# A change to a kernel

A Trainium2 kernel in raw Bass. Each change is traced through the code before it is run; then its result is given, and at the end why.

## The inputs

From the reference program:

~~~python
kernel_name = 'mk_decoder_preln_d1_seqx_r2_47ac77'
~~~

The reference program's inputs, by name, type and shape:

~~~text
x: float32 [16, 224, 512]
ctx_1024: float32 [16, 750, 512]
mask_1x1xSxS2_fk1: float32 [1, 1, 224, 750]
L0_attn_norm_w: float32 [512]
L0_attn_W_in: float32 [512, 2048]
L0_attn_conv_w: float32 [1024, 4]
L0_attn_conv_b: float32 [1024]
L0_attn_W_x: float32 [1024, 96]
L0_attn_W_dt: float32 [64, 1024]
L0_attn_b_dt: float32 [1024]
L0_attn_A_log: float32 [1024, 16]
L0_attn_D: float32 [1024]
L0_attn_W_out: float32 [1024, 512]
L0_xattn_Wq: float32 [512, 512]
L0_xattn_bq: float32 [512]
L0_xattn_Wk: float32 [512, 512]
L0_xattn_bk: float32 [512]
L0_xattn_Wv: float32 [512, 512]
L0_xattn_bv: float32 [512]
L0_xattn_Wo: float32 [512, 512]
L0_xattn_bo: float32 [512]
L0_ffn_w1: float32 [2048, 512]
L0_ffn_b1: float32 [2048]
L0_ffn_w2: float32 [512, 2048]
L0_ffn_b2: float32 [512]
~~~

## The kernel

This version passes the check below. Parts that the changes do not touch are left out, as marked.

~~~python
from contextlib import ExitStack
import numpy as np
import concourse.bass as bass
from concourse import mybir
P = 128
F32 = mybir.dt.float32
F32R = mybir.dt.float32r
ALU = mybir.AluOpType
ACT = mybir.ActivationFunctionType
AX_X = mybir.AxisListType.X
BANK = 512
EPS = 1e-5
NEG_INF_SCALE = -1e9
LOG1P_SMALL = 2.0 ** -8
class Memory:
    def __init__(self, nc, stack, prefix):
        self.nc, self.stack, self.prefix = nc, stack, prefix
    def sbuf(self, name, shape, dtype=F32):
        return self.stack.enter_context(self.nc.sbuf_tensor(self.prefix + name, shape, dtype))
    def arena(self, name, shape):
        self.sbuf(name, shape)
        return self.nc.sbuf_base - int(np.prod(shape[1:])) * 4
    def inside(self, name, shape, start, dtype=F32):
        return self.nc.alloc_sbuf_tensor_at(self.prefix + name, shape, dtype, offset=start)
    def psum(self, name, shape):
        return self.stack.enter_context(self.nc.psum_tensor(self.prefix + name, shape, F32))
# ... lines 27 to 33 left out
class Steps:
    def __init__(self, engine, sem):
        self.engine, self.sem, self.count = engine, sem, 0
    def after(self, instruction):
        instruction.then_inc(self.sem, 1)
        self.count += 1
    def settle(self):
        self.engine.wait_ge(self.sem, self.count)
class Shared:
    def __init__(self, mem, D, F):
        start = mem.arena("shared", [P, D // P, F])
        row = 4 * F
        self.w_in = [mem.inside(f"w_in{i}", [P, D // P, 2 * P], start + i * row // 2) for i in range(2)]
        self.kv_out = [mem.inside(f"kv_out{i}", [P, D], start + (4 + i) * row // 4) for i in range(2)]
        self.piece = mem.inside("piece", [P, D], start + 6 * row // 4)
        self.small = start + 7 * row // 4
        self.wv = mem.inside("wv", [P, D // P, D], start + 2 * row)
        self.ctx = [mem.inside(f"ctx{i}", [P, D // P, 250], start + (6 + i) * row // 2) for i in range(2)]
# ... lines 52 to 76 stand in the diff
    engine = steps.engine
    steps.after(engine.tensor_tensor(tmp, guess, guess, ALU.mult))
    steps.settle()
    steps.after(engine.tensor_tensor(tmp, tmp, value, ALU.mult))
    steps.settle()
    steps.after(engine.tensor_scalar(tmp, tmp, -0.5, 1.5, ALU.mult, ALU.add))
    steps.settle()
    return engine.tensor_tensor(out, tmp, guess, ALU.mult)
def mamba_phase(nc, t, x1_dram, bc_dram, du_dram, k_dram, v_dram, wsum, ident, shared, early):
    B, L, D = t["x"].shape
    TT = L // 2
    KD = D // P
    DI = t["W_out"].shape[0]
    M = DI // P
    R = t["W_dt"].shape[0]
    N = bc_dram.shape[1] // 2
# ... lines 93 to 95 left out
    TAPS = t["conv_w"].shape[1]
# ... lines 97 to 100 left out
    SLOTS = G4 * M
# ... lines 102 to 105 left out
    XS = 4
    AHEAD = 5
    WINS = len(shared.w_in)
    KC = 125
    CHUNKS = t["ctxT"].shape[2] // KC
    WIDE = 2 * KC
# ... lines 112 to 114 left out
    OUTS = len(shared.kv_out)
    LAST = M - 2
    SCALE = float(D // 16) ** -0.5
    assert TT <= P and 2 * L <= BANK and R + 2 * N <= P and CHUNK <= 2 * BANK and R == 64 and DG == 32
    assert (B - 1) % ZS == 0 and (B - 1) % XS == XS - 1
    pe, act, dve, pool, sp = nc.tensor, nc.scalar, nc.vector, nc.gpsimd, nc.sync
    with ExitStack() as stack:
        mem = Memory(nc, stack, "a_")
# ... lines 123 to 126 left out
        w_x, w_dt, h, hT, conv, du = (early[name] for name in ("w_x", "w_dt", "h", "scan_hT", "conv", "du"))
# ... lines 128 to 135 left out
        xt = [*(early[f"scan_xt{i}"] for i in range(XS - 1)), mem.sbuf("xt3", [TT, 2, D])]
        stats = mem.sbuf("stats", [TT, 2, 6])
        mv = mem.sbuf("mv", [TT, 2, 2])
        squares = mem.sbuf("squares", [TT, 2, 2])
        mean = mem.sbuf("mean", [TT, 2])
        guess = mem.sbuf("guess", [TT, 2, 2])
# ... lines 142 to 156 left out
        S = mem.semaphores(
            "weights", "w_out_in", "w_in0", "w_in1", "w_kv_in", "ctx0", "ctx1",
            "kv_ps", "kv", "kv_out0", "kv_out1",
            "xin0", "xin1", "xin2", "xin3", "xout0", "xout1", "xout2", "xout3", "piece", "bc_stored",
            "bc0", "bc1", "du_out", "rep0", "rep1", "rep2",
            "a_exp", "const", "log_small", "squares", "guess", "gain", "h", "res", "hT_ps", "hT", "x_ps", "z_ps",
# ... lines 163 to 170 left out
        ALL = B * SLOTS
        slots = range(-68, ALL + 50)
# ... lines 173 to 201 left out
        first = (16, 17, 18, 22, 24, 26, 28, 30, 31)
        usual = (1, 3, 5, 12, 14, 18, 20, 22, 24, 26, 30)
        last_but_one = (1, 3, 5, 12, 13, 14, 15, 16, 17, 18, 19, 20, 21, 22, 23, 24, 26, 28, 29, 30)
        last = (-1, 1, 2, 3, 5, 6, 7, 12, 13, 14, 15, 16, 17, 18, 19, 20, 21, 22, 23, 24)
# ... lines 206 to 209 left out
        for n, slot in enumerate(kv_slot):
# ... lines 211 to 214 left out
        bank_of = {}
# ... lines 216 to 230 left out
            def take_bank(unit, sem, value):
                bank = bank_of[unit] = turn[0] % BANKS
                turn[0] += 1
                if freed[bank] is not None:
                    pe.wait_ge(*freed[bank])
                freed[bank] = (S[sem], value)
                return bank
# ... lines 238 to 542 left out
            steps = Steps(dve, S["dve_step"])
# ... lines 544 to 613 left out
                dve.tensor_scalar(early["mask"][:], early["mask"][:], NEG_INF_SCALE, None, ALU.mult)
                dve.wait_ge(S["next_bq"], 16)
                dve.tensor_scalar(early["bq"][:], early["bq"][:], SCALE, None, ALU.mult)
# ... lines 617 to 620 left out
                    e = dve.tensor_scalar(early["ln"][:, i, :], early["xt0"][:, i, :], early["mv"][:, i, 0:1],
                                          early["rstd"][:, i:i + 1], ALU.subtract, ALU.mult)
# ... lines 623 to 640 left out
                    dve.tensor_scalar(a_neg[:], a_neg[:], -1.0, None, ALU.mult).then_inc(S["const"], 1)
# ... lines 642 to 656 left out
            steps = Steps(pool, S["pool_step"])
# ... lines 658 to 711 left out
                pool.tensor_scalar(early["var_eps"][:], early["mv"][:, :, 1], EPS, None, ALU.add).then_inc(S["next_var"], 1)
# ... lines 713 to 841 left out
        scalar_program()
        vector_program()
# ... lines 844 to 861 stand in the diff
    KD = D // P
    HEADS = 16
    DH = D // HEADS
    GROUP = P // DH
    GROUPS = HEADS // GROUP
    SLOTS = HEADS
    KC = 125
    CHUNKS = KEYS // KC
    HALF = KEYS // 2
    PAIRS = CHUNKS // 2
    SCALE = float(DH) ** -0.5
    N_ALL = B * SLOTS
    assert KC * CHUNKS == KEYS and CHUNKS % 2 == 0 and 2 * L <= BANK
    pe, act, dve, pool, sp = nc.tensor, nc.scalar, nc.vector, nc.gpsimd, nc.sync
    with ExitStack() as stack:
        mem = Memory(nc, stack, "b_")
        wq, wo, bq, mask, ln, hT = (early[name] for name in ("wq", "wo", "bq", "mask", "ln", "hT"))
        bv = mem.sbuf("bv", [P, KD])
        bv_wide = mem.sbuf("bv_wide", [P, KD, TT])
        bo = mem.sbuf("bo", [P, D])
        stats1, mv1, var_eps, guess, tmp, rstd = (early[n] for n in ("stats", "mv", "var_eps", "guess", "tmp", "rstd"))
# ... lines 883 to 885 left out
        xt = [early["xt0"], mem.sbuf("xt1", [TT, 2, D])]
        stats = mem.sbuf("stats", [TT, 2, 6])
        sc = [mem.sbuf(f"sc{i}", [TT, GROUP, KEYS]) for i in range(2)]
        half_min = mem.sbuf("half_min", [TT, 2, GROUP])
        nmax = mem.sbuf("nmax", [TT, 2, GROUP])
        esum = mem.sbuf("esum", [TT, 2, HEADS])
        rsum = mem.sbuf("rsum", [TT, 2, GROUP])
        rwide = mem.sbuf("rwide", [TT, 2, GROUP, DH])
# ... lines 894 to 909 stand in the diff
        def pairs_of(tile):
            return tile // PAIRS, tile % PAIRS
        def place(m, pair):
            first = m % 2 * 2 * CHUNKS + 4 * pair
# ... lines 914 to 916 left out
        def tensor_program():
            freed = [None, None]
            count = [0]
            def take_bank(unit, sem, value):
                bank = bank_of[unit] = count[0] % 2
                count[0] += 1
                if freed[bank] is not None:
                    pe.wait_ge(*freed[bank])
                freed[bank] = (S[sem], value)
                return bank
            def signal(unit, instruction):
                unit_of[unit] = unit_of.get("last", 0) + 1
                unit_of["last"] = unit_of[unit]
                instruction.then_inc(S["unit"], 1)
# ... lines 931 to 989 left out
            def weigh_v(b, g):
# ... lines 991 to 1001 left out
                mm.then_inc(S["pv"], 1)
            def out_proj(b, i):
                bank = take_bank(("o", b, i), "x2", 2 * b + i + 1)
                pe.wait_ge(S["oT"], GROUPS * (b + 1))
                for g in range(GROUPS):
# ... lines 1007 to 1016 stand in the diff
                    transpose_p(slot - 2, 0)
                for b in range(B):
# ... lines 1019 to 1025 left out
                for b in range(B):
# ... lines 1027 to 1030 left out
                    if 6 <= at < 6 + SLOTS and (at - 6) % 4 == 0:
                        spread_sums(b * GROUPS + (at - 6) // 4)
                    if at == SLOTS + 4:
                        out_proj(b, 0)
                    if at == SLOTS + 7:
# ... lines 1036 to 1041 stand in the diff
                act.wait_ge(S["unit"], unit_of["q", b * GROUPS - 1, 0])
                act.activation(hT[:, 2 * part:2 * part + 2, :],
                               ups[:, bank_of["hT", b, part], 0:2 * L].rearrange("p (k l) -> p k l", k=2),
                               ACT.Copy).then_inc(S["hT"], 1)
# ... lines 1046 to 1050 left out
            def keep_q(G):
# ... lines 1052 to 1055 left out
                act.activation(q32[G % 2][:], ups[:, bank_of["q", G, 0], 0:L], ACT.Identity, bias=bq[:, g:g + 1],
                               scale=SCALE).then_inc(S["q32"], 1)
# ... lines 1058 to 1067 left out
            def keep_pT(m, pair):
# ... lines 1069 to 1072 left out
                act.activation(place(m, pair), transposed(tile), ACT.Copy).then_inc(S["pt_act"], 1)
            def keep_sums(G):
                act.wait_ge(S["unit"], unit_of["r", G, 0])
                if G:
                    act.wait_ge(S["oT"], G)
# ... lines 1078 to 1088 stand in the diff
                if ready and slot % 2 == 0:
                    exponential(2 * slot - 2)
# ... lines 1091 to 1094 left out
                for b in range(B):
                    at = slot - b * SLOTS
                    if at == -5 and b:
                        guess_rsqrt(b)
                    if at == -4 and b:
                        keep_hT(b, 0)
# ... lines 1101 to 1112 stand in the diff
                for i in range(2):
                    steps.after(dve.bn_stats(stats1[:, i, :], xt[b % 2][:, i, :]))
                steps.settle()
                if b >= 2:
                    dve.wait_ge(S["ln"], b - 1)
# ... lines 1118 to 1121 left out
            def normalise(b):
# ... lines 1123 to 1126 left out
                for i in range(2):
                    e = dve.tensor_scalar(ln[:, i, :], xt[b % 2][:, i, :], mv1[:, i, 0:1], rstd[:, i:i + 1],
                                          ALU.subtract, ALU.mult)
                e.then_inc(S["ln"], 1)
            def widen_bv():
                dve.wait_ge(S["bv_in"], 16)
# ... lines 1133 to 1139 stand in the diff
                cols = slice(half * HALF, (half + 1) * HALF)
                dve.wait_ge(S["s_ps"], n + 1)
# ... lines 1142 to 1145 left out
                for j in range(GROUP):
                    dve.tensor_tensor_reduce(
                        out=sc[block % 2][:, j, cols], in0=sps[0:TT, j, 0:HALF], in1=mask[:, block % 2, cols],
                        scale=-1.0, scalar=3.0e38, op0=ALU.add, op1=ALU.min,
# ... lines 1150 to 1176 left out
                dve.tensor_tensor(oT[b % 2][:, g, :], ups[:, bank_of["pv", G, 0], 0:L], rb[:],
                                  ALU.mult).then_inc(S["oT"], 1)
# ... lines 1179 to 1183 left out
            def row_stats(b):
                dve.wait_ge(S["x2"], 2 * (b + 1))
                if b:
                    dve.wait_ge(S["stats"], b)
                for i in range(2):
                    e = dve.bn_stats(stats[:, i, :], xt[b % 2][:, i, :])
                e.then_inc(S["x2_read"], 1)
                dve.wait_ge(S["x2_read"], b + 1)
# ... lines 1192 to 1201 stand in the diff
                    at = slot - b * SLOTS
                    if 7 <= at < 7 + SLOTS and (at - 7) % 4 == 0:
# ... lines 1204 to 1218 left out
                for b in range(B):
                    at = slot - b * SLOTS
                    if at == SLOTS + 4:
# ... lines 1222 to 1227 stand in the diff
                pool.wait_ge(S["stats1"], b)
                if b >= 2:
                    pool.wait_ge(S["row_guess"], b - 1)
                pool.tensor_scalar(var_eps[:], mv1[:, :, 1], EPS, None, ALU.add).then_inc(S["row_var"], 1)
                pool.wait_ge(S["row_guess"], b)
                pool.wait_ge(S["row_var"], b)
# ... lines 1234 to 1239 stand in the diff
                else:
                    pool.wait_ge(S["bo"], 1)
                for i in range(2):
                    e = pool.tensor_tensor(xt[b % 2][:, i, :], xt[b % 2][:, i, :], bo[0:TT, :], ALU.add)
                e.then_inc(S["res"], 1)
            for slot in slots:
                for b in range(B):
                    at = slot - b * SLOTS
                    if at == -6 and b:
# ... lines 1249 to 1254 stand in the diff
                    sp.wait_ge(S[f"xout{b % 2}"], 16 * (b // 2))
                    sp.wait_ge(S["x2_read"], b - 1)
                sp.dma_start(xt[b % 2][:], x1_dram[b].rearrange("(i p) d -> p i d", p=TT)).then_inc(S[f"xin{b % 2}"], 16)
            def load_k(b):
                if b >= 2:
                    sp.wait_ge(S["s_ps"], SLOTS * (b - 1))
                sp.dma_start(keys[b % 2][:], k_dram[b]).then_inc(S[f"k{b % 2}"], 16)
            def store_x2(b):
# ... lines 1263 to 1269 stand in the diff
                if b >= 2:
                    sp.wait_ge(S["pv"], GROUPS * (b - 1))
# ... lines 1272 to 1280 stand in the diff
                        load_k(b)
                    if at == -8 and b:
                        load_x1(b)
                    if at == -4 and b:
                        load_v(b)
# ... lines 1286 to 1303 stand in the diff
    STEPS = B * L // T
    KD = D // P
# ... lines 1306 to 1364 stand in the diff
                    for part in range(2):
                        mm = pe.matmul(fps[:, n % 3, 0:T], s1[:, k, f * P:(f + 1) * P], hT[c % 2][part][:, k, :],
                                       start=(k == 0 and part == 0), stop=(k == KD - 1 and part == 1))
                mm.then_inc(S["f_ps"], 1)
# ... lines 1369 to 1395 stand in the diff
                engine.wait_ge(S["o_tile"], TILES * (c + 1))
# ... lines 1397 to 1454 stand in the diff
                if n > LAG:
                    after_second(dve, n - LAG - 1)
                dve.tensor_copy(gT[n % (LAG + 1)][0][:], g32[n % 2][:]).then_inc(S["g_hi"], 1)
            def scale_out(c):
                for i in range(TILES):
                    m = c * TILES + i
                    dve.wait_ge(S["o_tile"], m + 1)
                    if m >= 2:
                        dve.wait_ge(S["sum"], m - 1)
                    dve.tensor_tensor(prod[m % 2][:], ops[:, i, :], alpha2_row[:],
                                      ALU.mult).then_inc(S["prod"], 1)
            for slot in slots:
                if 0 <= slot < ALL:
# ... lines 1468 to 1483 stand in the diff
            def split_g(n):
                hi, lo = gT[n % (LAG + 1)]
                pool.wait_ge(S["g_hi"], n + 1)
                pool.tensor_tensor(lo[:], g32[n % 2][:], hi[:].bitcast(F32), ALU.subtract).then_inc(S["g_lo"], 1)
            def add_out(c):
                pool.wait_ge(S["res"], c + 1)
                for i in range(TILES):
                    m = c * TILES + i
                    pool.wait_ge(S["prod"], m + 1)
                    pool.tensor_tensor(xt[c % 3][:, i, :], xt[c % 3][:, i, :], prod[m % 2][:],
                                       ALU.add).then_inc(S["sum"], 1)
            for slot in slots:
                if 0 <= slot < ALL:
# ... lines 1497 to 1503 stand in the diff
        def sync_program():
            def load_x2(c):
# ... lines 1506 to 1514 stand in the diff
                    if at == -12:
                        load_x2(c)
                    if at == FT + LAG - 1:
# ... lines 1518 to 1534 stand in the diff
    B, L, D = t["x"].shape
    TT = L // 2
    N = (t["W_x"].shape[1] - t["W_dt"].shape[0]) // 2
    F = t["w1"].shape[0]
    x1_dram = nc.dram_tensor("x1_scratch", (B, L, D), F32).ap()
    x2_dram = nc.dram_tensor("x2_scratch", (B, L, D), F32).ap()
    mv_dram = nc.dram_tensor("mv_scratch", (B, L, 2), F32).ap()
    bc_dram = nc.dram_tensor("bc_scratch", (B, 2 * N, L), F32).ap()
    du_dram = nc.dram_tensor("du_scratch", (B, P, t["W_out"].shape[0] // P, 2, L), F32).ap()
    k_dram = nc.dram_tensor("k_scratch", (B, P, D // P, t["ctxT"].shape[2]), F32).ap()
    v_dram = nc.dram_tensor("v_scratch", (B, t["ctxT"].shape[2], D), F32).ap()
    with ExitStack() as stack:
        mem = Memory(nc, stack, "")
        ident = mem.sbuf("ident", [P, P])
# ... lines 1549 to 1558 stand in the diff
    def columns(a):
        return np.asarray(a).reshape(-1, P).T
# ... lines 1561 to 1570 left out
    arrays = {"x": i["x"], "ctxT": i["ctx_1024"].transpose(0, 2, 1), "mask": i["mask_1x1xSxS2_fk1"][0, 0],
              "ident": np.eye(P, dtype=np.float32), "fold": np.tile(np.eye(32, dtype=np.float32), (4, 1)), **mamba, **xattn, **ffn}
# ... lines 1573 to 1580 left out
~~~

## The check

Each version is built for the chip and then run in the instruction-level simulator with its race detector on. The run must end, and the outputs must be finite and agree with the reference within bounds. A version can fail by a data race, a semaphore race, a deadlock, NaN or inf, wrong values, a read of memory that it has not written, or a refusal by the build. The simulator fills memory that was never written with NaN and refuses most reads of bytes that still belong to an earlier tile. The race detector takes semaphore waits and drains, with what follows from them, as order. Queue order serves between TensorE's matmuls and transposes, except in the row-tile case below; on another engine it does not order a compute instruction's write after an earlier compute instruction's read, whatever the distance. It also counts as data races, when nothing orders them, two engines on one PSUM bank and 32-partition quadrant, reads included; two matmuls from different row tiles of one tiling mode into one bank and quadrant; and two Pool instructions in which different Q7 cores both read or both write the same 16 partitions, the cores being counted from each operand's start partition. A wait on an engine's compute instruction covers its earlier compute instructions. Most reads of SBUF or PSUM bytes last written under another tensor's name are refused, padding included.

## Change 1, to the kernel above

~~~diff
--- before.py
+++ after.py
@@ -52,25 +52,35 @@
         self.beside_ctx = start + 4 * row - 96
         self.raw_1, self.s1 = mem.inside("raw_w1", [P, D // P, F], start), mem.inside("s1", [P, D // P, F], start, F32R)
 class Early:
-    def __init__(self, mem, L, D, DI, R, N, KEYS, KC=125):
-        TT, KD, M = L // 2, D // P, DI // P
+    def __init__(self, mem, L, D, DI, R, N, KEYS, F, KC=125):
+        TT, KD, M, FT = L // 2, D // P, DI // P, F // P
         scan = (("w_x", [P, M, R + 2 * N]), ("w_dt", [R + 1, DI]), ("h", [TT, 2, D]), ("scan_hT", [P, KD, L]),
                 ("conv", [P, M, L]), ("du", [P, M, 2, L]), ("zs1", [P, M, L]), ("zs2", [P, M, L]),
                 *((f"scan_xt{i}", [TT, 2, D]) for i in range(3)))
-        attention = (("keys0", [P, KD, KEYS]), ("wq", [P, KD, D]), ("mask", [TT, 2, KEYS]), ("xt0", [TT, 2, D]),
-                     ("ln", [TT, 2, D]), ("hT", [P, KD, L]), ("bq", [P, KD]), ("mv", [TT, 2, 2]), ("var_eps", [TT, 2]),
-                     ("guess", [TT, 2]), ("tmp", [TT, 2]), ("rstd", [TT, 2]), ("stats", [TT, 2, 6]),
-                     ("v0", [KC, KEYS // KC, D]), ("wo", [P, KD, D]))
+        attention = (("keys0", [P, KD, KEYS]), ("v0", [KC, KEYS // KC, D]), ("wq", [P, KD, D]), ("xt0", [TT, 2, D]),
+                     ("ln", [TT, 2, D]), ("hT", [P, KD, L]), ("mask", [TT, 2, KEYS]), ("bq", [P, KD]), ("mv", [TT, 2, 2]),
+                     ("var_eps", [TT, 2]), ("guess", [TT, 2]), ("tmp", [TT, 2]), ("rstd", [TT, 2]), ("stats", [TT, 2, 6]),
+                     ("wo", [P, KD, D]), ("b1", [P, FT]), ("alpha1", [P, FT]), ("b2", [P, D]), ("alpha2_row", [P, D]))
         def words(shape):
             return -(-int(np.prod(shape[1:])) // 8) * 8
         sizes = [sum(words(shape) for _, shape in group) for group in (scan, attention)]
-        self.start = mem.arena("early", [P, max(sizes)])
-        self.tiles = {}
+        start = mem.arena("early", [P, max(sizes)])
+        self.tiles, place = {}, {}
         for group in (scan, attention):
-            at = self.start
+            at = start
             for name, shape in group:
-                self.tiles[name] = mem.inside("early_" + name, shape, at)
+                self.tiles[name], place[name] = mem.inside("early_" + name, shape, at), at
                 at += 4 * words(shape)
+        row = 4 * D
+        assert 4 * KEYS * KD >= 5 * row and KEYS // KC >= 6 and place["wo"] + KD * row >= place["hT"] + 8 * row
+        for name, shape, at, dtype in (
+            ("x_0", [P, 4, D], place["keys0"], F32), ("x_1", [P, 4, D], place["hT"], F32),
+            ("x_2", [P, 4, D], place["hT"] + 4 * row, F32), ("rows", [P, 4, D], place["v0"], F32),
+            ("rowsT_hi", [P, KD, 4 * P], place["wq"], F32R), ("rowsT_lo", [P, KD, 4 * P], place["xt0"], F32R),
+            *((f"{name}_w2_{i}", [P, D], at, dtype) for name, dtype in (("raw", F32), ("sign", F32R))
+              for i, at in enumerate((place["keys0"] + 4 * row, place["v0"] + 4 * row, place["v0"] + 5 * row))),
+        ):
+            self.tiles[name] = mem.inside("early_" + name, shape, at, dtype)
     def __getitem__(self, name):
         return self.tiles[name]
 def newton_rsqrt(steps, out, guess, value, tmp):
@@ -844,18 +854,7 @@
         gpsimd_program()
         sync_program()
         mem.end()
-def rstd_of_rows(act, steps, mem, S, mv, rstd):
-    dve = steps.engine
-    rows, tiles, _ = mv.shape
-    var_eps, guess, tmp = (mem.sbuf(n, [rows, tiles]) for n in ("row_var", "row_guess", "row_tmp"))
-    dve.tensor_scalar(var_eps[:], mv[:, :, 1], EPS, None, ALU.add).then_inc(S["row_var"], 1)
-    act.wait_ge(S["row_var"], 1)
-    act.activation(guess[:], var_eps[:], ACT.Ln).then_inc(S["row_log"], 1)
-    act.wait_ge(S["row_log"], 1)
-    act.activation(guess[:], guess[:], ACT.Exp, scale=-0.5).then_inc(S["row_guess"], 1)
-    dve.wait_ge(S["row_guess"], 1)
-    newton_rsqrt(steps, rstd[:], guess[:], var_eps[:], tmp[:]).then_inc(S["rstd"], 1)
-def attention_phase(nc, t, x1_dram, x2_dram, k_dram, v_dram, mv_dram, mv2, ident, shared, early):
+def attention_phase(nc, t, x1_dram, x2_dram, k_dram, v_dram, mv_dram, mv2, row_mv, wsum, ident, shared, early, sps):
     B, D, KEYS = t["ctxT"].shape
     L = x1_dram.shape[1]
     TT = L // 2
@@ -894,16 +893,31 @@
         pT = [mem.sbuf(f"pT{i}", [KC, 2, GROUP * CHUNKS, TT]) for i in range(2)]
         rb = mem.sbuf("rb", [P, L])
         oT = [mem.sbuf(f"oT{i}", [P, GROUPS, L]) for i in range(2)]
-        sps = mem.psum("sps", [P, 4, BANK])
+        x2_var, x2_guess, x2_tmp = (mem.sbuf(name, [TT, 2]) for name in ("x2_var", "x2_guess", "x2_tmp"))
+        alpha2 = mem.sbuf("alpha2", [P, KD])
+        diag = mem.sbuf("diag", [P, KD, P])
+        ones = mem.sbuf("ones", [P, P])
+        last_w2 = mem.arena("last_w2", [P, D])
+        raw_w2 = [*(early[f"raw_w2_{i}"] for i in range(3)), mem.inside("raw_w2_3", [P, D], last_w2)]
+        s2 = [*(early[f"sign_w2_{i}"] for i in range(3)), mem.inside("sign_w2_3", [P, D], last_w2, F32R)]
+        alpha1, alpha2_row, b1, b2 = (early[name] for name in ("alpha1", "alpha2_row", "b1", "b2"))
+        rows_in, rows, rowsT = early["x_0"], early["rows"], (early["rowsT_hi"], early["rowsT_lo"])
+        F = t["w1"].shape[0]
+        FT = F // P
+        T = 4 * P
+        LAST = (B - 1) * SLOTS
+        ROWS_AT = (LAST + 13, LAST + 15, LAST + 16, LAST + 17)
         tps = mem.psum("tps", [P, 2, BANK])
         ups = mem.psum("ups", [P, 2, BANK])
         S = mem.semaphores(
-            "bv_in", "rows", "w1_in", "k0", "k1",
+            "bv_in", "bo_in", "w1_in", "k0", "k1",
             "xin0", "xin1", "xout0", "xout1", "stats1", "row_var", "row_log", "row_guess", "rstd",
             "ln", "res", "unit", "hT", "q32", "v0", "v1", "bv", "bo",
             "s_ps", "ttr", "nmax", "exp", "t_ps", "pt_act", "pt_dve",
-            "rwide", "rb", "pv", "oT", "x2", "x2_read", "stats", "stats_out", "dve_step", "pool_step")
-        slots = range(-6, B * SLOTS + SLOTS // 2 + 1)
+            "rwide", "rb", "pv", "oT", "x2", "x2_read", "stats", "stats_out", "dve_step", "pool_step",
+            "x2_var", "x2_log", "x2_guess", "x2_rstd", "biases", "const", "alpha2", "alpha2_row", "s1", "mv_in0", "mv_in1",
+            "rows_in", "w2_in", "w2", "rows", "rows_hi", "rows_lo", "f_ps")
+        slots = range(-6, B * SLOTS + SLOTS // 2 + 2)
         unit_of, bank_of = {}, {}
         def loads(b):
             return b // 2 + b % 2
@@ -1007,10 +1021,33 @@
                     mm = pe.matmul(ups[0:TT, bank, :], oT[b % 2][:, g, i * TT:(i + 1) * TT], wo[:, g, :],
                                    start=(g == 0), stop=(g == GROUPS - 1))
                 signal(("o", b, i), mm)
+            def spread_alpha():
+                bank = take_bank("alpha", "alpha2_row", 1)
+                pe.wait_ge(S["const"], KD + 1)
+                for k in range(KD):
+                    mm = pe.matmul(ups[:, bank, k * P:(k + 1) * P], ones[:], diag[:, k, :], start=True, stop=True)
+                signal("alpha", mm)
+            def transpose_rows(k):
+                bank = take_bank(("rows", k), "rows_lo", k + 1)
+                pe.wait_ge(S["rows"], 1)
+                for i in range(4):
+                    mm = pe.transpose(ups[:, bank, i * P:(i + 1) * P], rows[:, i, k * P:(k + 1) * P], ident[:])
+                signal(("rows", k), mm)
+            def hidden(f):
+                pe.wait_ge(S["s1"], KD)
+                pe.wait_ge(S["rows_lo"], KD)
+                pe.wait_ge(S["ttr"], GROUP * N_ALL)
+                for k in range(KD):
+                    for part in range(2):
+                        mm = pe.matmul(sps[:, f, 0:T], shared.s1[:, k, f * P:(f + 1) * P], rowsT[part][:, k, :],
+                                       start=(k == 0 and part == 0), stop=(k == KD - 1 and part == 1))
+                mm.then_inc(S["f_ps"], 1)
             for slot in slots:
                 before = 2 <= slot <= N_ALL + 1
                 if slot == 3:
                     value_bias()
+                if slot == 8:
+                    spread_alpha()
                 if 0 <= slot < N_ALL:
                     scores(slot)
                 if before:
@@ -1036,6 +1073,11 @@
                         out_proj(b, 1)
                 if before:
                     transpose_p(slot - 2, 2)
+                if slot in ROWS_AT:
+                    transpose_rows(ROWS_AT.index(slot))
+            for f in range(3):
+                hidden(f)
+            pe.wait_ge(S["f_ps"], 3)
         def scalar_program():
             def keep_hT(b, part):
                 act.wait_ge(S["unit"], unit_of["hT", b, part])
@@ -1078,11 +1120,25 @@
                 act.activation(rb[:], ups[:, bank_of["r", G, 0], 0:L], ACT.Copy).then_inc(S["rb"], 1)
             def sign_w1(k):
                 act.wait_ge(S["w1_in"], 16)
-                act.activation(shared.s1[:, k, :], shared.raw_1[:, k, :], ACT.Sign)
+                act.activation(shared.s1[:, k, :], shared.raw_1[:, k, :], ACT.Sign).then_inc(S["s1"], 1)
+            def sign_w2(i):
+                act.wait_ge(S["w2_in"], 16 * 4)
+                act.activation(s2[i][:], raw_w2[i][:], ACT.Sign).then_inc(S["w2"], 1)
+            def guess_rsqrt_x2(b):
+                act.wait_ge(S["x2_var"], b + 1)
+                act.activation(x2_guess[:], x2_var[:], ACT.Ln).then_inc(S["x2_log"], 1)
+                act.wait_ge(S["x2_log"], b + 1)
+                act.activation(x2_guess[:], x2_guess[:], ACT.Exp, scale=-0.5).then_inc(S["x2_guess"], 1)
+            def keep_rows(k):
+                act.wait_ge(S["unit"], unit_of["rows", k])
+                act.wait_ge(S["unit"], unit_of["q", B * GROUPS - 1, 0])
+                act.activation(rowsT[0][:, k, :], ups[:, bank_of["rows", k], :], ACT.Copy).then_inc(S["rows_hi"], 1)
             for slot in slots:
                 before = 2 <= slot <= N_ALL + 1
                 if slot - 3 * SLOTS in range(KD):
                     sign_w1(slot - 3 * SLOTS)
+                if slot - LAST - 10 in range(4):
+                    sign_w2(slot - LAST - 10)
                 ready = 1 <= slot <= N_ALL
                 if before:
                     keep_pT(slot - 2, 0)
@@ -1101,12 +1157,17 @@
                         keep_hT(b, 1)
                     if 6 <= at < 6 + SLOTS and (at - 6) % 4 == 0:
                         keep_sums(b * GROUPS + (at - 6) // 4)
+                    if at == SLOTS + 9:
+                        guess_rsqrt_x2(b)
                 if ready:
                     exponential(2 * slot - 1 - slot % 2)
                 if before:
                     keep_pT(slot - 2, 2)
                 if ready and slot % 2:
                     exponential(2 * slot - 1)
+                if slot in ROWS_AT:
+                    keep_rows(ROWS_AT.index(slot))
+            act.preload_act_table_set("gelu_and_others")
         def vector_program(steps):
             def stats_of_x1(b):
                 dve.wait_ge(S[f"xin{b % 2}"], 16 * loads(b))
@@ -1133,7 +1194,7 @@
                 dve.tensor_copy(bv_wide[:], bv[:].unsqueeze(2).broadcast_to([P, KD, TT])).then_inc(S["bv"], 1)
             def fold_bv():
                 dve.wait_ge(S["unit"], unit_of["bv"])
-                dve.wait_ge(S["rows"], 16)
+                dve.wait_ge(S["bo_in"], 16)
                 dve.tensor_tensor(bo[0:TT, :], bo[0:TT, :], ups[0:TT, bank_of["bv"], :], ALU.add).then_inc(S["bo"], 1)
             def negate_and_mask(n):
                 block, half = n // 2, n % 2
@@ -1192,10 +1253,40 @@
                 for i in range(2):
                     e = dve.bn_aggr(mv2[:, 2 * b + i, :], stats[:, i, :])
                 e.then_inc(S["stats"], 1)
+            def scales():
+                dve.tensor_scalar(alpha1[:], wsum[:, 0:FT], 1.0 / D, None, ALU.mult)
+                dve.tensor_reduce(alpha2[:], wsum[:, FT:].rearrange("p (r c) -> p r c", c=F // D), AX_X,
+                                  ALU.add).then_inc(S["alpha2"], 1)
+                dve.wait_ge(S["alpha2"], 1)
+                for k in range(KD):
+                    dve.tensor_scalar(diag[:, k, :], ident[:], alpha2[:, k:k + 1], 1.0 / F, ALU.mult,
+                                      ALU.mult).then_inc(S["const"], 1)
+                dve.memset(ones[:], 1.0).then_inc(S["const"], 1)
+            def keep_alpha():
+                dve.wait_ge(S["unit"], unit_of["alpha"])
+                dve.tensor_copy(alpha2_row[:], ups[:, bank_of["alpha"], 0:D]).then_inc(S["alpha2_row"], 1)
+            def normalise_rows():
+                dve.wait_ge(S["rows_in"], 16)
+                dve.wait_ge(S["mv_in0"], 16)
+                dve.wait_ge(S["pv"], GROUPS * (B - 1))
+                for i in range(4):
+                    e = dve.tensor_scalar(rows[:, i, :], rows_in[:, i, :], row_mv[:, i, 0:1], row_mv[:, i, 1:2],
+                                          ALU.subtract, ALU.mult)
+                e.then_inc(S["rows"], 1)
+            def split_rows(k):
+                dve.wait_ge(S["rows_hi"], k + 1)
+                dve.wait_ge(S["unit"], unit_of["hT", B - 1, 1])
+                dve.wait_ge(S["xout0"], 16 * (B // 2))
+                dve.tensor_tensor(rowsT[1][:, k, :], ups[:, bank_of["rows", k], :], rowsT[0][:, k, :].bitcast(F32),
+                                  ALU.subtract).then_inc(S["rows_lo"], 1)
             for slot in slots:
                 before = 2 <= slot <= N_ALL + 1
                 if slot == 2:
                     widen_bv()
+                if slot == 6:
+                    scales()
+                if slot == 9:
+                    keep_alpha()
                 if slot == 5:
                     fold_bv()
                 for b in range(B):
@@ -1222,6 +1313,10 @@
                         add_residual(b, 0)
                     if at == SLOTS + 7:
                         add_residual(b, 1)
+                if slot == LAST + 11:
+                    normalise_rows()
+                if slot in ROWS_AT:
+                    split_rows(ROWS_AT.index(slot))
         def gpsimd_program():
             steps = Steps(pool, S["pool_step"])
             def rsqrt_of_rows(b):
@@ -1234,6 +1329,14 @@
                 if b >= 2:
                     pool.wait_ge(S["ln"], b - 1)
                 newton_rsqrt(steps, rstd[:], guess[:], var_eps[:], tmp[:]).then_inc(S["rstd"], 1)
+            def rsqrt_of_x2(b):
+                pool.wait_ge(S["stats"], b + 1)
+                if b:
+                    pool.wait_ge(S["x2_guess"], b)
+                pool.tensor_scalar(x2_var[:], mv2[:, 2 * b:2 * b + 2, 1], EPS, None, ALU.add).then_inc(S["x2_var"], 1)
+                pool.wait_ge(S["x2_guess"], b + 1)
+                pool.wait_ge(S["x2_var"], b + 1)
+                newton_rsqrt(steps, mv2[:, 2 * b:2 * b + 2, 1], x2_guess[:], x2_var[:], x2_tmp[:]).then_inc(S["x2_rstd"], 1)
             def add_bo(b):
                 if b:
                     pool.wait_ge(S["ln"], b)
@@ -1249,6 +1352,8 @@
                         rsqrt_of_rows(b)
                     if at == -6:
                         add_bo(b)
+                    if at == SLOTS + 8:
+                        rsqrt_of_x2(b)
         def sync_program():
             def load_x1(b):
                 if b >= 2:
@@ -1263,7 +1368,7 @@
                 sp.wait_ge(S["x2"], 2 * (b + 1))
                 sp.dma_start(x2_dram[b].rearrange("(i p) d -> p i d", p=TT), xt[b % 2][:]).then_inc(S[f"xout{b % 2}"], 16)
             def store_stats(b):
-                sp.wait_ge(S["stats"], b + 1)
+                sp.wait_ge(S["x2_rstd"], b + 1)
                 sp.dma_start(mv_dram[b].rearrange("(i p) c -> p i c", p=TT),
                              mv2[:, 2 * b:2 * b + 2, :]).then_inc(S["stats_out"], 16)
             def load_v(b):
@@ -1272,9 +1377,30 @@
                 sp.dma_start(v[b % 2][:], v_dram[b].rearrange("(c p) d -> p c d", p=KC)).then_inc(S[f"v{b % 2}"], 16)
             def load_w1():
                 sp.dma_start(shared.raw_1[:], t["w1T"].rearrange("(k p) f -> p k f", p=P)).then_inc(S["w1_in"], 16)
+            def load_mv(first, last, sem):
+                sp.wait_ge(S["stats_out"], 16 * -(-last * P // L))
+                sp.dma_start(row_mv[:, first:last, :],
+                             mv_dram.rearrange("b l c -> (b l) c").rearrange("(n p) c -> p n c", p=P)[:, first:last, :]
+                             ).then_inc(S[sem], 16)
+            def load_rows():
+                sp.wait_ge(S["s_ps"], SLOTS * (B - 1))
+                sp.dma_start(rows_in[:], x2_dram.rearrange("b l d -> (b l) d").rearrange("(n p) d -> p n d", p=P)[:, 0:4, :]
+                             ).then_inc(S["rows_in"], 16)
+            def load_w2():
+                sp.wait_ge(S["pv"], GROUPS * (B - 1))
+                for i in range(4):
+                    sp.dma_start(raw_w2[i][:], t["w2T"][i * P:(i + 1) * P, :]).then_inc(S["w2_in"], 16)
+            ready = (B - 1) * L // P
             for slot in slots:
                 if slot == 2 * SLOTS:
                     load_w1()
+                if slot == LAST - SLOTS:
+                    load_mv(0, 4, "mv_in0")
+                if slot == LAST + 4:
+                    load_rows()
+                    load_w2()
+                if slot == LAST + 9:
+                    load_mv(4, ready, "mv_in1")
                 for b in range(B):
                     at = slot - b * SLOTS
                     if at == -6 and b:
@@ -1286,18 +1412,23 @@
                     if at == SLOTS + 8:
                         store_x2(b)
                         store_stats(b)
+            sp.wait_ge(S["mv_in1"], 16)
             sp.wait_ge(S["stats_out"], 16 * B)
             for b in range(B - 2, B):
                 sp.wait_ge(S[f"xout{b % 2}"], 16 * (b // 2 + 1))
+            sp.wait_ge(S["biases"], 16 * 2)
         act.dma_start(bv[:], t["bv"]).then_inc(S["bv_in"], 16)
-        act.dma_start(bo[:], t["bo"].partition_broadcast(P)).then_inc(S["rows"], 16)
+        act.dma_start(bo[:], t["bo"].partition_broadcast(P)).then_inc(S["bo_in"], 16)
+        for dst, src in ((b1[:], t["b1"]), (b2[:], t["b2"].partition_broadcast(P))):
+            act.dma_start(dst, src).then_inc(S["biases"], 16)
         tensor_program()
         scalar_program()
         vector_program(Steps(dve, S["dve_step"]))
         gpsimd_program()
         sync_program()
         mem.end()
-def ffn_phase(nc, t, x2_dram, mv_dram, out, wsum, ident, shared, early):
+        return s2
+def ffn_phase(nc, t, x2_dram, mv_dram, out, row_mv, ident, shared, early, first_s2, sps):
     B, L, D = x2_dram.shape
     TILES = 4
     T = TILES * P
@@ -1306,59 +1437,46 @@
     F = t["w1"].shape[0]
     FT = F // P
     LAG = 2
-    assert T <= BANK and D <= BANK and B * L % T == 0 and wsum.shape[1] == FT + F // D * KD
+    assert T <= BANK and D <= BANK and B * L % T == 0
     pe, act, dve, pool, sp = nc.tensor, nc.scalar, nc.vector, nc.gpsimd, nc.sync
     with ExitStack() as stack:
         mem = Memory(nc, stack, "c_")
         s1 = shared.s1
-        w2, s2 = mem.inside("raw_w2", [P, FT, D], early.start), mem.inside("s2", [P, FT, D], early.start, F32R)
-        b1 = mem.sbuf("b1", [P, FT])
-        b2 = mem.sbuf("b2", [P, D])
-        ones = mem.sbuf("ones", [P, P])
-        alpha1 = mem.sbuf("alpha1", [P, FT])
-        alpha2 = mem.sbuf("alpha2", [P, KD])
-        diag = mem.sbuf("diag", [P, KD, P])
-        alpha2_row = mem.sbuf("alpha2_row", [P, D])
-        mv = mem.sbuf("mv", [P, B * L // P, 2])
-        rstd = mem.sbuf("rstd", [P, B * L // P])
-        xt = [mem.sbuf(f"xt{i}", [P, TILES, D]) for i in range(3)]
-        ln = mem.sbuf("ln", [P, TILES, D])
-        hT = [[mem.sbuf(f"hT{i}_{n}", [P, KD, T], F32R) for n in ("hi", "lo")] for i in range(2)]
+        QUARTER = F // D
+        b1, b2, alpha1, alpha2_row = (early[name] for name in ("b1", "b2", "alpha1", "alpha2_row"))
+        places = [mem.arena(f"w2_{a}", [P, QUARTER, D]) for a in range(1, KD)]
+        w2 = [mem.inside(f"raw_w2_{a}", [P, QUARTER, D], place) for a, place in enumerate(places, 1)]
+        signs = [mem.inside(f"sign_w2_{a}", [P, QUARTER, D], place, F32R) for a, place in enumerate(places, 1)]
+        s2 = [*(tile[:] for tile in first_s2), *(tile[:, i, :] for tile in signs for i in range(QUARTER))]
+        xt = [early[f"x_{i}"] for i in range(3)]
+        ln = early["rows"]
+        hT = [[early["rowsT_hi"], early["rowsT_lo"]], [mem.sbuf(f"hT1_{n}", [P, KD, T], F32R) for n in ("hi", "lo")]]
         g32 = [mem.sbuf(f"g32_{i}", [P, T]) for i in range(2)]
         gT = [[mem.sbuf(f"gT{i}_{n}", [P, T], F32R) for n in ("hi", "lo")] for i in range(LAG + 1)]
         prod = [mem.sbuf(f"prod{i}", [P, D]) for i in range(2)]
-        tps = mem.psum("tps", [P, BANK])
-        fps = mem.psum("fps", [P, 3, BANK])
+        fps, tps = sps[:, 0:3, :], sps[:, 3, :]
         ops = mem.psum("ops", [P, TILES, BANK])
         S = mem.semaphores(
-            "weights", *(f"w2_{a}" for a in range(KD)), "xin0", "xin1", "xin2", "xout0", "xout1", "xout2",
-            "mv_in", "row_var", "row_log", "row_guess", "rstd", "alpha1", "const", "alpha2_ps", "alpha2", "sign",
-            "ln", "res", "h_ps", "h_hi", "h_lo", "f_ps", "gelu", "g_hi", "g_lo", "o_ps", "o_tile", "prod", "sum",
-            "dve_step")
+            *(f"w2_{a}" for a in range(1, KD)), "xin0", "xin1", "xin2", "xout0", "xout1", "xout2", "mv_in", "sign", "ln", "res", "h_ps", "h_hi", "h_lo", "f_ps", "gelu", "g_hi", "g_lo", "o_ps", "o_tile", "prod", "sum")
         w2T = t["w2T"].rearrange("(a c p) d -> a p c d", p=P, c=F // D)
-        quarter = [slice(a * (F // D), (a + 1) * (F // D)) for a in range(KD)]
         x2_tiles = x2_dram.rearrange("b l d -> (b l) d").rearrange("(n p) d -> p n d", p=P)
         out_tiles = out.rearrange("b l d -> (b l) d").rearrange("(n p) d -> p n d", p=P)
-        slots = range(-12, STEPS * FT + LAG + 1)
+        slots = range(STEPS * FT + LAG + 1)
         ALL = STEPS * FT
+        MADE = 3
+        ready = (B - 1) * L // P
         def tensor_program():
-            pe.wait_ge(S["weights"], 16 * 2)
-            pe.wait_ge(S["const"], KD + 2)
-            for k in range(KD):
-                mm = pe.matmul(tps[:, k * P:(k + 1) * P], ones[:], diag[:, k, :], start=True, stop=True)
-            mm.then_inc(S["alpha2_ps"], 1)
-            pe.wait_ge(S["alpha2"], 1)
             def transpose_h(c, k):
-                pe.wait_ge(S["ln"], c + 1)
-                if c * KD + k:
-                    pe.wait_ge(S["h_lo"], c * KD + k)
+                pe.wait_ge(S["ln"], c)
+                if (c - 1) * KD + k:
+                    pe.wait_ge(S["h_lo"], (c - 1) * KD + k)
                 for i in range(TILES):
                     mm = pe.transpose(tps[:, i * P:(i + 1) * P], ln[:, i, k * P:(k + 1) * P], ident[:])
                 mm.then_inc(S["h_ps"], 1)
             def hidden(n):
                 c, f = n // FT, n % FT
                 if f == 0:
-                    pe.wait_ge(S["h_lo"], (c + 1) * KD)
+                    pe.wait_ge(S["h_lo"], c * KD)
                 if n >= 3:
                     pe.wait_ge(S["gelu"], n - 2)
                 for k in range(KD):
@@ -1369,27 +1487,29 @@
             def second(n):
                 c, f = n // FT, n % FT
                 pe.wait_ge(S["g_lo"], n + 1)
-                if c == 0 and f % (F // D) == 0:
-                    pe.wait_ge(S["sign"], f // (F // D) + 1)
+                if c == 0 and f and f % QUARTER == 0:
+                    pe.wait_ge(S["sign"], f // QUARTER)
                 for i in range(TILES):
                     if f == 0 and c:
                         pe.wait_ge(S["prod"], TILES * (c - 1) + i + 1)
                     for part in range(2):
-                        mm = pe.matmul(ops[:, i, :], gT[n % (LAG + 1)][part][:, i * P:(i + 1) * P], s2[:, f, :],
+                        mm = pe.matmul(ops[:, i, :], gT[n % (LAG + 1)][part][:, i * P:(i + 1) * P], s2[f],
                                        start=(f == 0 and part == 0), stop=(f == FT - 1 and part == 1))
                     if f == FT - 1:
                         mm.then_inc(S["o_tile"], 1)
                 if f < FT - 1:
                     mm.then_inc(S["o_ps"], 1)
             for slot in slots:
-                if 0 <= slot < ALL:
+                if MADE <= slot < ALL:
                     hidden(slot)
                 if LAG <= slot < ALL + LAG:
                     second(slot - LAG)
-                for c in range(STEPS):
+                for c in range(1, STEPS):
                     at = slot - c * FT
                     if -6 <= at < -6 + KD:
                         transpose_h(c, at + 6)
+        def loads(c):
+            return c // 3 + (c % 3 > 0)
         def after_second(engine, n):
             c, f = n // FT, n % FT
             if f == FT - 1:
@@ -1397,58 +1517,46 @@
             else:
                 engine.wait_ge(S["o_ps"], c * (FT - 1) + f + 1)
         def scalar_program():
-            act.wait_ge(S["weights"], 16 * 2)
-            act.wait_ge(S["alpha1"], 1)
             def sign_w2(a):
                 act.wait_ge(S[f"w2_{a}"], 16)
-                act.activation(s2[:, quarter[a], :], w2[:, quarter[a], :], ACT.Sign).then_inc(S["sign"], 1)
+                act.activation(signs[a - 1][:], w2[a - 1][:], ACT.Sign).then_inc(S["sign"], 1)
             def keep_h(c, k):
-                act.wait_ge(S["h_ps"], c * KD + k + 1)
+                act.wait_ge(S["h_ps"], (c - 1) * KD + k + 1)
                 if c >= 2:
-                    act.wait_ge(S["f_ps"], (c - 1) * FT)
+                    act.wait_ge(S["f_ps"], (c - 1) * FT - MADE)
                 act.activation(hT[c % 2][0][:, k, :], tps[:, 0:T], ACT.Copy).then_inc(S["h_hi"], 1)
             def gelu(n):
                 f = n % FT
-                act.wait_ge(S["f_ps"], n + 1)
+                if n >= MADE:
+                    act.wait_ge(S["f_ps"], n + 1 - MADE)
                 if n >= 2:
                     act.wait_ge(S["g_lo"], n - 1)
                 act.activation(g32[n % 2][:], fps[:, n % 3, 0:T], ACT.Gelu, scale=alpha1[:, f:f + 1],
                                bias=b1[:, f:f + 1]).then_inc(S["gelu"], 1)
             for slot in slots:
-                if slot + 1 in range(0, FT, F // D):
-                    sign_w2((slot + 1) // (F // D))
+                if slot + 1 in range(QUARTER, FT, QUARTER):
+                    sign_w2((slot + 1) // QUARTER)
                 if 0 <= slot < ALL:
                     gelu(slot)
-                for c in range(STEPS):
+                for c in range(1, STEPS):
                     at = slot - c * FT
                     if -6 <= at < -6 + KD:
                         keep_h(c, at + 6)
-        def vector_program(steps):
-            dve.wait_ge(S["weights"], 16 * 2)
-            dve.tensor_scalar(alpha1[:], wsum[:, 0:FT], 1.0 / D, None, ALU.mult).then_inc(S["alpha1"], 1)
-            dve.tensor_reduce(alpha2[:], wsum[:, FT:].rearrange("p (r c) -> p r c", c=F // D), AX_X,
-                              ALU.add).then_inc(S["const"], 1)
-            dve.wait_ge(S["const"], 1)
-            for k in range(KD):
-                dve.tensor_scalar(diag[:, k, :], ident[:], alpha2[:, k:k + 1], 1.0 / F, ALU.mult,
-                                  ALU.mult).then_inc(S["const"], 1)
-            dve.memset(ones[:], 1.0).then_inc(S["const"], 1)
-            dve.wait_ge(S["alpha2_ps"], 1)
-            dve.tensor_copy(alpha2_row[:], tps[:, 0:D]).then_inc(S["alpha2"], 1)
-            dve.wait_ge(S["alpha2"], 1)
-            dve.wait_ge(S["rstd"], 1)
+        def vector_program():
             def normalise(c):
-                dve.wait_ge(S[f"xin{c % 3}"], 16 * (c // 3 + 1))
-                if c:
-                    dve.wait_ge(S["h_ps"], c * KD)
+                dve.wait_ge(S[f"xin{c % 3}"], 16 * loads(c))
+                if c >= 2:
+                    dve.wait_ge(S["h_ps"], (c - 1) * KD)
+                if c == STEPS - 1:
+                    dve.wait_ge(S["mv_in"], 16)
                 for i in range(TILES):
                     n = TILES * c + i
-                    e = dve.tensor_scalar(ln[:, i, :], xt[c % 3][:, i, :], mv[:, n, 0:1], rstd[:, n:n + 1],
+                    e = dve.tensor_scalar(ln[:, i, :], xt[c % 3][:, i, :], row_mv[:, n, 0:1], row_mv[:, n, 1:2],
                                           ALU.subtract, ALU.mult)
                 e.then_inc(S["ln"], 1)
             def split_h(c, k):
                 hi, lo = hT[c % 2]
-                dve.wait_ge(S["h_hi"], c * KD + k + 1)
+                dve.wait_ge(S["h_hi"], (c - 1) * KD + k + 1)
                 dve.tensor_tensor(lo[:, k, :], tps[:, 0:T], hi[:, k, :].bitcast(F32), ALU.subtract).then_inc(S["h_lo"], 1)
             def split_g(n):
                 dve.wait_ge(S["gelu"], n + 1)
@@ -1468,16 +1576,16 @@
                     split_g(slot)
                 for c in range(STEPS):
                     at = slot - c * FT
-                    if at == -8:
+                    if at == -8 and c:
                         normalise(c)
-                    if -6 <= at < -6 + KD:
+                    if -6 <= at < -6 + KD and c:
                         split_h(c, at + 6)
                     if at == FT + LAG - 1:
                         scale_out(c)
         def gpsimd_program():
-            pool.wait_ge(S["weights"], 16 * 2)
             def add_b2(c):
-                pool.wait_ge(S["ln"], c + 1)
+                if c:
+                    pool.wait_ge(S["ln"], c)
                 for i in range(TILES):
                     e = pool.tensor_tensor(xt[c % 3][:, i, :], xt[c % 3][:, i, :], b2[:], ALU.add)
                 e.then_inc(S["res"], 1)
@@ -1497,7 +1605,7 @@
                     split_g(slot)
                 for c in range(STEPS):
                     at = slot - c * FT
-                    if at == -8:
+                    if at == -8 or slot == c == 0:
                         add_b2(c)
                     if at == FT + LAG - 1:
                         add_out(c)
@@ -1506,9 +1614,15 @@
                 if c >= 3:
                     sp.wait_ge(S[f"xout{c % 3}"], 16 * (c // 3))
                 sp.dma_start(xt[c % 3][:], x2_tiles[:, TILES * c:TILES * (c + 1), :]).then_inc(S[f"xin{c % 3}"], 16)
+            def load_mv():
+                sp.dma_start(row_mv[:, ready:, :], mv_dram.rearrange("b l c -> (b l) c").rearrange("(n p) c -> p n c", p=P)
+                             [:, ready:, :]).then_inc(S["mv_in"], 16)
             def store_out(c):
                 sp.wait_ge(S["sum"], TILES * (c + 1))
                 sp.dma_start(out_tiles[:, TILES * c:TILES * (c + 1), :], xt[c % 3][:]).then_inc(S[f"xout{c % 3}"], 16)
+            for a in range(1, KD):
+                sp.dma_start(w2[a - 1][:], w2T[a]).then_inc(S[f"w2_{a}"], 16)
+            load_mv()
             for slot in slots:
                 for c in range(STEPS):
                     at = slot - c * FT
@@ -1518,17 +1632,9 @@
                         store_out(c)
             for c in range(STEPS - 3, STEPS):
                 sp.wait_ge(S[f"xout{c % 3}"], 16 * (c // 3 + 1))
-        act.dma_start(mv[:], mv_dram.rearrange("b l c -> (b l) c").rearrange("(n p) c -> p n c", p=P)).then_inc(S["mv_in"], 16)
-        for dst, src in ((b1[:], t["b1"]), (b2[:], t["b2"].partition_broadcast(P))):
-            act.dma_start(dst, src).then_inc(S["weights"], 16)
-        for a in range(KD):
-            act.dma_start(w2[:, quarter[a], :], w2T[a]).then_inc(S[f"w2_{a}"], 16)
-        dve_steps = Steps(dve, S["dve_step"])
-        dve.wait_ge(S["mv_in"], 16)
-        rstd_of_rows(act, dve_steps, mem, S, mv, rstd)
         tensor_program()
         scalar_program()
-        vector_program(dve_steps)
+        vector_program()
         gpsimd_program()
         sync_program()
 def decoder_layer(nc, t, out):
@@ -1549,10 +1655,13 @@
         mv2 = mem.sbuf("mv2", [TT, 2 * B, 2])
         wsum = mem.sbuf("wsum", [P, F // P + F // D * (D // P)])
         shared = Shared(mem, D, F)
-        early = Early(mem, L, D, t["W_out"].shape[0], t["W_dt"].shape[0], N, t["ctxT"].shape[2])
+        row_mv = mem.sbuf("row_mv", [P, B * L // P, 2])
+        early = Early(mem, L, D, t["W_out"].shape[0], t["W_dt"].shape[0], N, t["ctxT"].shape[2], F)
         mamba_phase(nc, t, x1_dram, bc_dram, du_dram, k_dram, v_dram, wsum, ident, shared, early)
-        attention_phase(nc, t, x1_dram, x2_dram, k_dram, v_dram, mv_dram, mv2, ident, shared, early)
-        ffn_phase(nc, t, x2_dram, mv_dram, out, wsum, ident, shared, early)
+        sps = mem.psum("sps", [P, 4, BANK])
+        first_s2 = attention_phase(nc, t, x1_dram, x2_dram, k_dram, v_dram, mv_dram, mv2, row_mv, wsum, ident, shared,
+                                   early, sps)
+        ffn_phase(nc, t, x2_dram, mv_dram, out, row_mv, ident, shared, early, first_s2, sps)
 def kernel(**inputs):
     import concourse.bacc as bacc
     from concourse.bass_utils import run_bass_kernel_spmd
~~~

### Trace

1. Hunks in order.
   - `Early`: reorders the attention tiles (v0 second, mask after hT), appends b1, alpha1, b2, alpha2_row, and adds aliases x_0..2, rows, rowsT_hi/lo, raw/sign_w2_0..2.
   - `rstd_of_rows` is removed. The attention phase gains row_mv, wsum, sps, x2_* tiles, diag, ones, last_w2, new semaphores and one more slot.
   - TensorE gains `spread_alpha`, `transpose_rows`, `hidden`. ScalarE gains increments on `s1`, `sign_w2`, `guess_rsqrt_x2`, `keep_rows`. VectorE gains `scales`, `keep_alpha`, `normalise_rows`, `split_rows`. Pool gains `rsqrt_of_x2`. SP gains `load_mv`, `load_rows`, `load_w2`.
   - FFN: step 0's inputs and hidden units 0..2 come ready made; counts shift by MADE = 3; w2 quarter 0 comes from attention; bias loads and rstd work leave.

2. Shapes. GROUP = 4 with 16 heads gives DH = 32, D = 512, KD = 4, GROUPS = 4, row = 2048 bytes. `first_s2` has 4 tiles, so F = 2048, FT = 16. B is a multiple of 4 by `(B - 1) % XS == XS - 1`, so B-1 is odd. L is at most 256 and B*L is a multiple of 512.

3. Are aliases written while old tiles are read? The last batch is odd, so it uses keys1, v1, xt1. x_0 and raw_w2_0 lie in keys0: `sp.wait_ge(S["s_ps"], SLOTS * (B - 1))` ends batch B-2's scores. rows and raw_w2_1, 2 lie in v0: `GROUPS * (B - 1)` on `pv` ends its reads, and both SP and VectorE wait for it. rowsT_hi is exactly wq (8192 bytes): `keep_rows` waits for the last q unit. rowsT_lo covers xt0 and ln (4096 + 4096): `split_rows` waits for the last hT unit and `xout0` at 16*(B//2). Closed.

4. Names: rows_in is DMA-written as x_0 and read as x_0, also by FFN's `add_b2(0)`. raw_w2 and sign_w2 alias in place, each read under the name that wrote it. `tile[:]` and `tile[:, i, :]` give 16 entries, s2[0..15].

5. Does s2[3] survive the attention stack's release? FFN takes 3*8192 + 2*8192 + 2*2048 + 6*2048 + 2*2048 = 61440 bytes. Before last_w2, attention places bo 2048, xt1 4096, two sc tiles, two pT tiles, oT, diag and ones. Even at KEYS = 750 and L = 128, sc is 24000, pT 24576, oT 4096, diag 2048, ones 512, bv_wide 1024, rwide 1024, rb 512: already above 63900, so last_w2 starts beyond FFN's tiles. The full space total cannot be formed, since some tiles are left out.

6. Pool's rsqrt: `x2_var` is rewritten for batch b after `x2_guess` reaches b, when ScalarE has read it; `newton_rsqrt` settled its own read. x2_tmp's previous last read is covered because Pool waits on its own later `x2_var` increment. ScalarE rewrites x2_guess only after `x2_var` b+1, which covers Pool's earlier multiply. The last trip needs slot LAST+25, and the range ends exclusively at LAST+26. No fault.

7. PSUM: `hidden(f)` writes sps banks 0..2 after `ttr` reaches GROUP*N_ALL, so VectorE has finished reading. `split_rows` follows `rows_hi`, so ScalarE and VectorE do not share the ups bank at once. FFN has sps 4 + ops 4 = 8 banks.

8. FFN counts: `hidden(3)` waits gelu 1; `gelu(3)` waits f_ps 1, which hidden(3) gives. `keep_h(2, k)` waits f_ps 16 - 3 = 13, i.e. units 3..15. `hidden(16)` waits h_lo 4, from c = 1. `second(4)` waits sign 1. loads(0..4) = 0, 1, 1, 1, 2, matching one fewer load of slot 0. These hold.

9. Does `load_rows` read x2_dram after its stores? Before slot LAST+4, SP in `load_x1(B-1)` and `load_x1(B-2)` has waited for xout1 and xout0 through batches B-3 and B-4. For B = 8 that covers batches 0..5, and 512 rows need 2 to 4 batches when L is 256 to 128. Closed by those waits.

10. Is mv_dram equally ordered before `load_mv(0, 4, "mv_in0")`? Its only wait is `sp.wait_ge(S["stats_out"], 16 * -(-last * P // L))` with last = 4. For L = 256 that is 32, for L = 192 it is 48, for L = 128 it is 64.
    `store_stats(b)` is issued at slot 16(b+1)+8, each adding 16 to the same `stats_out`. The load stands at LAST - SLOTS = 16(B-2), so batches 0..B-4 have been issued: 5 stores at B = 8, 13 at B = 16. For B = 8, L = 256, five stores can be outstanding while the wait asks for two.

11. Could something order those stores? `store_stats` waits only `x2_rstd`, and Pool raises that with no wait on `stats_out`. `xout0/1` belong to the x2 stores. No printed SP line waits on `stats_out` before this one; the end wait 16*B is exact but later. So batch 2's increments can stand in for batch 0's.
    The Trainium skill's DMA page says DMAs from one issuer do not complete in FIFO order, and that two in flight on one semaphore can satisfy a wait early. The wait is therefore one that different increments can meet, and the read of mv_dram is not tied to stores 0 and 1.

12. Could the count be exact for some shape? It needs ceil(512/L) = B-3. At B = 8 that is 5, while L as a multiple of 64 gives 8, 4, 3 or 2. At B = 16 it is 13, while multiples of 32 give 16, 8, 6, 4, 3 or 2. B = 4 has one store issued and needs at least two, which would hang. No such shape is clean.

13. The second load: ready = (B-1)*L//P; for B = 8, L = 256 that is 14 and the wait is 16*7. By slot LAST+9 exactly B-1 = 7 stores have been issued, so it is exact. `w2_in` at 64 and `biases` at 32 are also full totals.

14. Mamba's prefetch waits for the moved v0, wq, ln and mask are left out, so whether they still cover the scan tiles now beneath cannot be judged.

15. Weighing: the alias, PSUM and FFN counts hold on the printed lines. The partial wait on `stats_out` at slot LAST - SLOTS is a fault on the order alone, whatever the timing, and comes before any consequence in the values. The forecast is a semaphore race. The remaining doubt is how the detector treats stores of one queue issued far apart, and the unseen prefetch lines.

Verdict before the run: it fails with a semaphore race (chance of passing: 34 in 100).

### Result

The version passed the check. It also gave the right result on a Trainium2 chip.

## Why change 1 passed

A near version read memory that it had not written, or went out of bounds:

~~~text
RuntimeError: Attempt to read data for psum tensor c_fps (id: 7) accessed memory that's potentially conflicting with
  - b_sps (line 26, 
~~~

From that version to this one (the hunks that bear on the fault; one other is left out):

~~~diff
--- before.py
+++ after.py
@@ -855,5 +855,5 @@
         sync_program()
         mem.end()
-def attention_phase(nc, t, x1_dram, x2_dram, k_dram, v_dram, mv_dram, mv2, row_mv, wsum, ident, shared, early):
+def attention_phase(nc, t, x1_dram, x2_dram, k_dram, v_dram, mv_dram, mv2, row_mv, wsum, ident, shared, early, sps):
     B, D, KEYS = t["ctxT"].shape
     L = x1_dram.shape[1]
@@ -908,5 +908,4 @@
         LAST = (B - 1) * SLOTS
         ROWS_AT = (LAST + 13, LAST + 15, LAST + 16, LAST + 17)
-        sps = mem.psum("sps", [P, 4, BANK])
         tps = mem.psum("tps", [P, 2, BANK])
         ups = mem.psum("ups", [P, 2, BANK])
@@ -1429,6 +1428,6 @@
         sync_program()
         mem.end()
-        return last_w2
-def ffn_phase(nc, t, x2_dram, mv_dram, out, row_mv, ident, shared, early, last_w2):
+        return s2
+def ffn_phase(nc, t, x2_dram, mv_dram, out, row_mv, ident, shared, early, first_s2, sps):
     B, L, D = x2_dram.shape
     TILES = 4
@@ -1457,6 +1455,5 @@
         gT = [[mem.sbuf(f"gT{i}_{n}", [P, T], F32R) for n in ("hi", "lo")] for i in range(LAG + 1)]
         prod = [mem.sbuf(f"prod{i}", [P, D]) for i in range(2)]
-        fps = mem.psum("fps", [P, 3, BANK])
-        tps = mem.psum("tps", [P, BANK])
+        fps, tps = sps[:, 0:3, :], sps[:, 3, :]
         ops = mem.psum("ops", [P, TILES, BANK])
         S = mem.semaphores(
@@ -1662,6 +1659,8 @@
         early = Early(mem, L, D, t["W_out"].shape[0], t["W_dt"].shape[0], N, t["ctxT"].shape[2], F)
         mamba_phase(nc, t, x1_dram, bc_dram, du_dram, k_dram, v_dram, wsum, ident, shared, early)
-        last_w2 = attention_phase(nc, t, x1_dram, x2_dram, k_dram, v_dram, mv_dram, mv2, row_mv, wsum, ident, shared, early)
-        ffn_phase(nc, t, x2_dram, mv_dram, out, row_mv, ident, shared, early, last_w2)
+        sps = mem.psum("sps", [P, 4, BANK])
+        first_s2 = attention_phase(nc, t, x1_dram, x2_dram, k_dram, v_dram, mv_dram, mv2, row_mv, wsum, ident, shared,
+                                   early, sps)
+        ffn_phase(nc, t, x2_dram, mv_dram, out, row_mv, ident, shared, early, first_s2, sps)
 def kernel(**inputs):
     import concourse.bacc as bacc
~~~

The place where the near version broke was PSUM. Attention's `hidden(f)` now leaves three hidden units in `sps`, and FFN's `gelu(n)` reads them for n below MADE without writing those banks first.

The near version allocated `sps` inside attention and read the banks through FFN's own `mem.psum("fps", [P, 3, BANK])`. Its message names exactly that pair: a read of `c_fps` over bytes of `b_sps`. The deciding rule is the check's: most reads of bytes last written under another tensor's name are refused. Here `sps = mem.psum("sps", [P, 4, BANK])` stands in `decoder_layer`, and `fps, tps = sps[:, 0:3, :], sps[:, 3, :]` are views of it, so name and storage survive the phase change.

The suspected `stats_out` wait is also covered. With B = 16, `load_x1(14)` at slot 216 has waited for `xout0` at 112, which includes `store_x2(12)`. That store was issued after `store_stats(0)` to `store_stats(11)`. The Trainium skill's DMA page says a semaphore increment is a strongly ordered write that lands after every earlier write of its SDMA engine. With equally split stores, twelve stats stores have landed before slot 224, enough for 512 rows at L of 128 or more. That the detector credits this same order is likely, but the run does not show it.

The trace in hindsight. Steps 10, 11, 12 and 15 went wrong. Step 10 counted five stats stores as possibly outstanding at B = 8, though by the same order the first four would have landed. Step 11 found no earlier wait on `stats_out`, set `xout0/1` aside as belonging to the x2 stores, and concluded that nothing tied the load to the first stores. It did not test whether the waits on `xout0` and `xout1`, already used in step 9, also cover the stats stores issued before those x2 stores.

At B = 16, `sp.wait_ge(S[f"xout{b % 2}"], 16 * (b // 2))` in `load_x1(14)` does cover them, through the strongly ordered increment described on the cited page. The wait for 32, 48 or 64 is then met by increments already landed, whichever later one arrives. Step 12's demand for an exact count was therefore too strict.

Step 7 counted eight banks and the reader order, but did not ask under which tensor name FFN reads attention's hidden units; step 4 asked this only of SBUF. `fps, tps = sps[:, 0:3, :], sps[:, 3, :]` answers it. Step 5's bound assumes L of at least 128.

To carry over. When a partial wait on a shared DMA semaphore looks early, check whether full waits on later DMAs of the same queue and the same SDMA engines already cover the earlier stores. When a result crosses a phase boundary in PSUM, check that it is read under the tensor name that wrote it.
